# A change to a kernel

A Trainium2 kernel in Tile. Each change is traced through the code before it is run; then its result is given, and at the end why.

## The inputs

From the reference program:

~~~python
kernel_name = 'mk_xattn_ffn_d2_seqx_r4_0a30f8'
~~~

The reference program's inputs, by name, type and shape:

~~~text
x: float32 [16, 112, 256]
ctx_1024: float32 [16, 375, 256]
mask_BxS_bk1: bool [16, 112]
L0_xattn_Wq: float32 [256, 1024]
L0_xattn_Wk: float32 [256, 1024]
L0_xattn_Wv: float32 [256, 1024]
L0_xattn_Wo: float32 [1024, 256]
L0_xattn_bo: float32 [256]
L0_ffn_gate_w: float32 [2, 256]
L0_ffn_w1: float32 [2, 256, 1024]
L0_ffn_b1: float32 [2, 1024]
L0_ffn_w2: float32 [2, 1024, 256]
L0_ffn_b2: float32 [2, 256]
L0_ffn_sw1: float32 [256, 1024]
L0_ffn_sb1: float32 [1024]
L0_ffn_sw2: float32 [1024, 256]
L0_ffn_sb2: float32 [256]
L1_ffn_weight_int8: int8 [256, 256]
L1_ffn_weight_scale: float32 [256, 1]
L1_ffn_bias: float32 [256]
~~~

## The kernel

This version passes the check below.

~~~python
from contextlib import ExitStack
import concourse.bass as bass
import concourse.tile as tile
from concourse import bass_isa, mybir
from concourse._compat import with_exitstack
from concourse.masks import make_identity
F32 = mybir.dt.float32
I32 = mybir.dt.int32
BF16 = mybir.dt.bfloat16
I8 = mybir.dt.int8
U8 = mybir.dt.uint8
AF = mybir.ActivationFunctionType
ALU = mybir.AluOpType
AX = mybir.AxisListType
PSUM = bass.MemoryType.PSUM
P = 128
B, S, D = 16, 112, 256
SK = 375
KC, NKC = 125, 3
H, DH = 16, 64
INNER = H * DH
HID = 1024
DC = D // P
MC = INNER // P
FC = HID // P
GB = 2
NG = B // GB
GT = GB * S
EPS_LN = 1e-5
EPS_Q = 1e-5
NEG_BIG = 1e9
QSCALE = DH ** -0.5
ESCALE = D ** -0.5
ROUND = 1.5 * 2.0**23
UN = 4
UD = INNER // UN
WARM = 4
RSQRT_SEED = 0x5F3759DF
@with_exitstack
def tile_kernel(
    ctx: ExitStack,
    tc: tile.TileContext,
    x,
    ctx_in,
    mask_t,
    wq,
    wk,
    wv,
    wo,
    bo,
    gate_wt,
    w1,
    b1_t,
    w2,
    b2_t,
    sw1,
    sb1_t,
    sw2,
    sb2_t,
    wi8_t,
    wscale,
    bias,
    out,
):
    nc = tc.nc
    ctx.enter_context(tc.manual_schedule())
    wpool = ctx.enter_context(tc.tile_pool(name="weights", bufs=1))
    const = ctx.enter_context(tc.tile_pool(name="const", bufs=1))
    ctxp = ctx.enter_context(tc.tile_pool(name="ctx", bufs=6))
    tmp = ctx.enter_context(tc.tile_pool(name="tmp", bufs=2))
    small = ctx.enter_context(tc.tile_pool(name="small", bufs=4))
    first_att = ExitStack()
    awpool = first_att.enter_context(tc.tile_pool(name="att_weights", bufs=1))
    act = first_att.enter_context(tc.tile_pool(name="act", bufs=2))
    ps_sc = ctx.enter_context(tc.tile_pool(name="ps_sc", bufs=2, space=PSUM))
    ps_pp = ctx.enter_context(tc.tile_pool(name="ps_pp", bufs=1, space=PSUM))
    ps_pa = ctx.enter_context(tc.tile_pool(name="ps_pa", bufs=1, space=PSUM))
    ps_gen = ctx.enter_context(tc.tile_pool(name="ps_gen", bufs=2, space=PSUM))
    def gen(name):
        return ps_gen.tile([P, 512], F32, tag="gen", name=name)
    def turned(name):
        return ps_pp.tile([P, 512], F32, tag="pp", name=name)
    xall = const.tile([S, B, D], F32, tag="x", name="x")
    xs = [xall[:, b, :] for b in range(B)]
    ctx_nat = {}
    def load_ctx(b, again=False):
        t = ctxp.tile([KC, NKC, D], F32, tag="ctx_nat", name=f"ctx{b}_{int(again)}", bufs=3)
        nc.sync.dma_start(out=t, in_=ctx_in[b].rearrange("(c p) d -> p c d", p=KC))
        ctx_nat[b] = t
    def weight(src, name, dma, parts=1, pool=wpool):
        rows, cols = src.shape
        t = pool.tile([P, rows // P, cols], F32, tag=name, name=name)
        view = src.rearrange("(c p) n -> p c n", p=P)
        step = cols // parts
        for i in range(parts):
            sl = slice(i * step, (i + 1) * step)
            dma.dma_start(out=t[:, :, sl], in_=view[:, :, sl])
        return t
    t = ctxp.tile([KC, NKC, D], F32, tag="ctx_nat", name="ctx0_0", bufs=3)
    view = ctx_in[0].rearrange("(c p) d -> p c d", p=KC)
    nc.scalar.dma_start(out=t[:S], in_=view[:S])
    nc.sync.dma_start(out=xall[:, 0:2, :], in_=x[0:2].rearrange("b s d -> s b d"))
    nc.sync.dma_start(out=t[S:], in_=view[S:])
    ctx_nat[0] = t
    ones = const.tile([1, P], F32, tag="ones", name="ones")
    nc.vector.memset(ones, 1.0)
    nc.scalar.activation(ones[:, 0:1], ones[:, 1:2], AF.Identity)
    first_w = {
        n: awpool.tile([P, DC, INNER], F32, tag=n, name=n) for n in ("wk", "wq", "wv")
    }
    for k in range(UN):
        sl = slice(k * UD, (k + 1) * UD)
        for n, src, dma in (("wk", wk, nc.sync), ("wq", wq, nc.scalar), ("wv", wv, nc.sync)):
            dma.dma_start(
                out=first_w[n][:, :, sl], in_=src.rearrange("(c p) n -> p c n", p=P)[:, :, sl]
            )
        if k == 1:
            load_ctx(1)
    wk_sb, wq_sb, wv_sb = (first_w[n] for n in ("wk", "wq", "wv"))
    nc.sync.dma_start(out=xall[:, 2:4, :], in_=x[2:4].rearrange("b s d -> s b d"))
    wo_sb = weight(wo, "wo", nc.sync, 1, awpool)
    nc.sync.dma_start(out=xall[:, 4:, :], in_=x[4:].rearrange("b s d -> s b d"))
    sw1_sb = weight(sw1, "sw1", nc.sync)
    sw2_sb = weight(sw2, "sw2", nc.sync)
    w1_sb = [None, None]
    w2_sb = [None, None]
    for e in (1, 0):
        w1_sb[e] = weight(w1[e], f"w1_{e}", nc.sync)
        w2_sb[e] = weight(w2[e], f"w2_{e}", nc.sync)
    idle = tmp.tile([P, SK], F32, tag="e", name="idle", bufs=2)
    nc.vector.memset(idle, 0.0)
    pi = gen("pi")
    for _ in range(WARM):
        nc.tensor.matmul(pi[:, :SK], idle[:, :P], idle, start=True, stop=True)
    ident = const.tile([P, P], F32, tag="ident", name="ident")
    make_identity(nc, ident)
    def row_to_all(src, name):
        t = const.tile([S, D], F32, tag=name, name=name)
        nc.gpsimd.dma_start(out=t, in_=src.partition_broadcast(S))
        return t
    def small_const(src, name, dtype=F32):
        t = const.tile(list(src.shape), dtype, tag=name, name=name)
        nc.gpsimd.dma_start(out=t, in_=src)
        return t
    bo_bc = row_to_all(bo, "bo")
    gw_sb = small_const(gate_wt, "gate")
    b1_sb = small_const(b1_t, "b1")
    sb1_sb = small_const(sb1_t, "sb1")
    b2_sb = small_const(b2_t, "b2")
    sb2_sb = small_const(sb2_t, "sb2")
    mask_sb = small_const(mask_t, "mask", I32)
    ws_bc = row_to_all(wscale, "wscale")
    bias_bc = row_to_all(bias, "bias")
    wi8_sb = tmp.tile([P, DC, D // 4], I32, tag="m1", name="wi8")
    nc.gpsimd.dma_start(out=wi8_sb, in_=wi8_t.rearrange("(c p) n -> p c n", p=P))
    b2sum = const.tile([P, DC], F32, tag="b2sum", name="b2sum")
    negb = const.tile([S, B], F32, tag="negb", name="negb")
    wi_sb = const.tile([P, DC, D], BF16, tag="wi", name="wi")
    def late_constants():
        nc.vector.tensor_tensor(b2sum, b2_sb[:, 0, :], b2_sb[:, 1, :], ALU.add)
        nc.vector.tensor_tensor(b2sum, b2sum, sb2_sb, ALU.add)
        nc.vector.tensor_scalar(negb, mask_sb.bitcast(U8), 1.0, NEG_BIG, ALU.subtract, ALU.mult)
        nc.vector.tensor_copy(wi_sb, wi8_sb.bitcast(I8))
    def rsqrt(v, n, name):
        y = small.tile([S, n], F32, tag=f"rs_y{n}", name=f"y_{name}")
        t = small.tile([S, n], F32, tag=f"rs_t{n}", name=f"t_{name}")
        nc.vector.tensor_scalar(
            y.bitcast(I32), v.bitcast(I32), 1, None, ALU.logical_shift_right
        )
        nc.vector.tensor_scalar(
            y.bitcast(I32), y.bitcast(I32), -1.0, float(RSQRT_SEED), ALU.mult, ALU.add
        )
        w = small.tile([S, n], F32, tag=f"rs_w{n}", name=f"w_{name}")
        nc.vector.tensor_scalar(w, v, -0.5, None, ALU.mult)
        for _ in range(3):
            if n == 1:
                nc.vector.scalar_tensor_tensor(t, y, w, y, ALU.mult, ALU.mult)
            else:
                nc.vector.tensor_tensor(t, y, y, ALU.mult)
                nc.vector.tensor_tensor(t, t, w, ALU.mult)
            nc.vector.scalar_tensor_tensor(y, t, 1.5, y, ALU.add, ALU.mult)
        return y
    def stats(bs, name):
        n = len(bs)
        mv = small.tile([S, n, 2], F32, tag=f"mv{n}", name=f"mv_{name}")
        for i, b in enumerate(bs):
            st = small.tile([S, 6], F32, tag="bn", name=f"bn_{name}_{i}")
            nc.vector.bn_stats(st, xs[b])
            nc.vector.bn_aggr(mv[:, i, :], st)
        v = small.tile([S, n], F32, tag=f"var{n}", name=f"var_{name}")
        nc.vector.tensor_scalar(v, mv[:, :, 1], EPS_LN, None, ALU.add)
        return mv, rsqrt(v, n, name)
    def normalize(b, mv, rstd, i, name):
        xn = tmp.tile([S, D], F32, tag="xn", name=f"xn_{name}_{b}", bufs=4)
        nc.vector.tensor_scalar(
            xn, xs[b], mv[:, i, 0:1], rstd[:, i : i + 1], ALU.subtract, ALU.mult
        )
        return xn
    def transposed(dst, src, name):
        pt = gen(f"pt_{name}")
        for c in range(DC):
            nc.tensor.transpose(
                pt[:, c * S : (c + 1) * S], src[:, c * P : (c + 1) * P], ident[:S, :S]
            )
        nc.scalar.copy(dst, pt[:, : DC * S].rearrange("p (c s) -> p c s", c=DC))
    ctxT, kT, vv, qT, xT0 = {}, {}, {}, {}, {}
    def ctxT_part(b, dc):
        if dc == 0:
            ctxT[b] = ctxp.tile([P, DC, SK], F32, tag="ctxT", name=f"ctxT{b}")
        pt = gen(f"pc_{b}_{dc}")
        for c in range(NKC):
            nc.tensor.transpose(
                pt[:, c * KC : (c + 1) * KC],
                ctx_nat[b][:, c, dc * P : (dc + 1) * P],
                ident[:KC, :KC],
            )
        if b == 0:
            nc.scalar.copy(ctxT[b][:, dc, :], pt[:, :SK])
        else:
            nc.vector.tensor_copy(ctxT[b][:, dc, :], pt[:, :SK])
    def make_kT(b, m):
        pk = gen(f"pk_{b}_{m}")
        for dc in range(DC):
            nc.tensor.matmul(
                pk[:, :SK],
                wk_sb[:, dc, m * P : (m + 1) * P],
                ctxT[b][:, dc, :],
                start=(dc == 0),
                stop=(dc == DC - 1),
            )
        t = act.tile([P, SK], F32, tag="kT", name=f"kT_{b}_{m}", bufs=4)
        nc.scalar.copy(t, pk[:, :SK])
        kT[b, m] = t
    def make_v(b, k, cs):
        if cs[0] == 0:
            vv[b, k] = act.tile([KC, NKC, UD], F32, tag="v", name=f"v_{b}_{k}", bufs=2)
        pv = gen(f"pv_{b}_{k}_{cs[0]}")
        for n, c in enumerate(cs):
            for dc in range(DC):
                nc.tensor.matmul(
                    pv[:KC, n * UD : (n + 1) * UD],
                    ctxT[b][:, dc, c * KC : (c + 1) * KC],
                    wv_sb[:, dc, k * UD : (k + 1) * UD],
                    start=(dc == 0),
                    stop=(dc == DC - 1),
                )
        n = len(cs)
        nc.vector.tensor_copy(
            vv[b, k][:, cs[0] : cs[0] + n, :],
            pv[:KC, : n * UD].rearrange("p (c n) -> p c n", c=n),
        )
    norm0 = {}
    def q_norm(g):
        bs = range(g * GB, (g + 1) * GB)
        mv, rstd = stats(bs, f"l0_{g}")
        norm0[g] = [normalize(b, mv, rstd, i, "l0") for i, b in enumerate(bs)]
        for b in bs:
            nc.gpsimd.tensor_tensor(xs[b], xs[b], bo_bc, ALU.add)
    def q_turn(g, i):
        if i == 0:
            xT0[g] = act.tile([P, DC, GT], F32, tag="xT0", name=f"xT0_{g}", bufs=1)
        transposed(xT0[g][:, :, i * S : (i + 1) * S], norm0[g][i], f"x0_{g}_{i}")
    def make_q(g, m):
        pq = gen(f"pq_{g}_{m}")
        for dc in range(DC):
            nc.tensor.matmul(
                pq[:, :GT],
                wq_sb[:, dc, m * P : (m + 1) * P],
                xT0[g][:, dc, :],
                start=(dc == 0),
                stop=(dc == DC - 1),
            )
        t = act.tile([P, GT], F32, tag="qT", name=f"qT_{g}_{m}", bufs=MC + 2)
        if m % 2:
            nc.vector.tensor_scalar(t, pq[:, :GT], QSCALE, None, ALU.mult)
        else:
            nc.scalar.mul(t, pq[:, :GT], QSCALE)
        qT[g, m] = t
    probs, pTs, oT = {}, {}, {}
    soft = {}
    def scores(u):
        b, k = divmod(u, UN)
        g, i = divmod(b, GB)
        for j2 in range(2):
            m = 2 * k + j2
            sc = ps_sc.tile([P, 2, 512], F32, tag="sc", name=f"sc_{b}_{m}")
            for j in range(2):
                r = slice(j * DH, (j + 1) * DH)
                nc.tensor.matmul(
                    sc[:S, j, :SK],
                    qT[g, m][r, i * S : (i + 1) * S],
                    kT[b, m][r, :],
                    start=True,
                    stop=True,
                )
            nmax = small.tile([S, 2], F32, tag="nmax", name=f"nmax_{b}_{m}")
            nc.vector.tensor_reduce(nmax, sc[:S, :, :SK], AX.X, ALU.max, negate=True)
            soft[u, j2] = (sc, nmax)
        probs[u] = []
    def exps(u, j2):
        sc, nmax = soft.pop((u, j2))
        den = small.tile([S, 2], F32, tag="den", name=f"den_{u}_{j2}")
        for j in range(2):
            p = act.tile([S, SK], F32, tag="p", name=f"p_{u}_{j2}_{j}", bufs=8)
            nc.scalar.activation(
                p, sc[:S, j, :SK], AF.Exp, bias=nmax[:, j : j + 1], accum_out=den[:, j : j + 1]
            )
            probs[u].append(p)
        soft[u, j2] = den
    def divide(u, j2):
        den = soft.pop((u, j2))
        rden = small.tile([S, 2], F32, tag="rden", name=f"rden_{u}_{j2}")
        nc.vector.reciprocal(rden, den)
        for j in range(2):
            p = probs[u][2 * j2 + j]
            nc.gpsimd.tensor_scalar(p, p, rden[:, j : j + 1], None, ALU.mult)
    def probs_T(p, name, on_act, pool, tag, bufs):
        pt = turned(f"pp_{name}")
        for c in range(NKC):
            nc.tensor.transpose(
                pt[:KC, c * S : (c + 1) * S], p[:, c * KC : (c + 1) * KC], ident[:S, :S]
            )
        t = pool.tile([KC, NKC * S], F32, tag=tag, name=f"pT_{name}", bufs=bufs)
        if on_act:
            nc.scalar.copy(t, pt[:KC, : NKC * S])
        else:
            nc.vector.tensor_copy(t, pt[:KC, : NKC * S])
        return t
    def unit_T(u, h):
        b, k = divmod(u, UN)
        pTs[u, h] = probs_T(probs[u][h], f"{b}_{k}_{h}", h >= 2, act, "pT", 8)
    def weighted(u):
        b, k = divmod(u, UN)
        if k == 0:
            oT[b] = act.tile([P, MC, S], F32, tag="oT", name=f"oT_{b}")
        pa = ps_pa.tile([P, 512], F32, tag="pa", name=f"pa_{b}_{k}")
        for j2 in range(2):
            for c in range(NKC):
                for j in range(2):
                    h = 2 * j2 + j
                    nc.tensor.matmul(
                        pa[j * DH : (j + 1) * DH, j2 * S : (j2 + 1) * S],
                        vv[b, k][:, c, h * DH : (h + 1) * DH],
                        pTs[u, h][:, c * S : (c + 1) * S],
                        start=(c == 0),
                        stop=(c == NKC - 1),
                    )
        nc.vector.tensor_copy(
            oT[b][:, 2 * k : 2 * k + 2, :],
            pa[:, : 2 * S].rearrange("p (c s) -> p c s", c=2),
        )
    ffn_in, norm1 = {}, {}
    def attention_out(b):
        po = gen(f"po_{b}")
        for m in range(MC):
            nc.tensor.matmul(
                po[:S, :D], oT[b][:, m, :], wo_sb[:, m, :], start=(m == 0), stop=(m == MC - 1)
            )
        nc.vector.tensor_tensor(xs[b], po[:S, :D], xs[b], ALU.add)
        mv, rstd = stats([b], f"l1_{b}")
        norm1[b] = normalize(b, mv, rstd, 0, "l1")
    def ffn_turn(b):
        g, i = divmod(b, GB)
        if i == 0:
            ffn_in[g] = [
                tmp.tile([P, DC, GT], F32, tag=f"ffn_x{k}", name=f"ffn_x{k}_{g}") for k in range(2)
            ]
        xT, m1T = ffn_in[g]
        sl = slice(i * S, (i + 1) * S)
        xn = norm1[b]
        transposed(xT[:, :, sl], xn, f"x1_{b}")
    def gate(b):
        g, i = divmod(b, GB)
        xT, m1T = ffn_in[g]
        sl = slice(i * S, (i + 1) * S)
        xn = norm1[b]
        pg = gen(f"pg_{b}")
        for dc in range(DC):
            nc.tensor.matmul(
                pg[:S, :2], xT[:, dc, sl], gw_sb[:, dc, :], start=(dc == 0), stop=(dc == DC - 1)
            )
        gs = small.tile([S, 2], F32, tag="gs", name=f"gs_{b}")
        nc.vector.tensor_copy(gs, pg[:S, :2])
        second = small.tile([S, 1], F32, tag="second", name=f"second_{b}")
        nc.vector.tensor_tensor(second, gs[:, 1:2], gs[:, 0:1], ALU.is_gt)
        m1 = tmp.tile([S, D], F32, tag="m1", name=f"m1_{b}")
        nc.gpsimd.tensor_scalar(m1, xn, second, None, ALU.mult)
        norm1[b] = m1
    def ffn_turn_masked(b):
        g, i = divmod(b, GB)
        transposed(ffn_in[g][1][:, :, i * S : (i + 1) * S], norm1[b], f"m1_{b}")
    class Experts:
        def __init__(self, g):
            self.g, self.n, self.before = g, 0, None
            self.acc = None
            xT, m1T = ffn_in[g]
            self.steps = []
            for k, (src, wa, ba, wb) in enumerate(
                (
                    (xT, sw1_sb, sb1_sb, sw2_sb),
                    (m1T, w1_sb[1], b1_sb[:, 1, :], w2_sb[1]),
                    (xT, w1_sb[0], b1_sb[:, 0, :], w2_sb[0]),
                )
            ):
                self.steps += [(k, f, src, wa, ba, wb) for f in range(FC)]
        def second_layer(self, n, hT):
            _, f, _, _, _, wb = self.steps[n]
            for dc in range(DC):
                nc.tensor.matmul(
                    self.acc[:, dc, :GT],
                    wb[:, f, dc * P : (dc + 1) * P],
                    hT,
                    start=(n == 0),
                    stop=(n == len(self.steps) - 1),
                )
        def run(self, count):
            g = self.g
            if self.acc is None:
                self.acc = ps_sc.tile([P, 2, 512], F32, tag="sc", name=f"acc_{g}")
            for _ in range(count):
                n = self.n
                if n == len(self.steps):
                    return
                k, f, src, wa, ba, wb = self.steps[n]
                if k == 2 and f == 0:
                    xT, m1T = ffn_in[g]
                    nc.gpsimd.tensor_tensor(xT, xT, m1T, ALU.subtract)
                ph = gen(f"ph_{g}_{n}")
                for dc in range(DC):
                    nc.tensor.matmul(
                        ph[:, :GT],
                        wa[:, dc, f * P : (f + 1) * P],
                        src[:, dc, :],
                        start=(dc == 0),
                        stop=(dc == DC - 1),
                    )
                hT = tmp.tile([P, GT], F32, tag="hT", name=f"hT_{g}_{n}", bufs=3)
                if n % 2:
                    nc.vector.tensor_scalar(hT, ph[:, :GT], ba[:, f : f + 1], 0.0, ALU.add, ALU.max)
                else:
                    nc.scalar.activation(hT, ph[:, :GT], AF.Relu, bias=ba[:, f : f + 1])
                if self.before is not None:
                    self.second_layer(n - 1, self.before)
                self.before = hT
                self.n += 1
        def end(self):
            g = self.g
            self.second_layer(len(self.steps) - 1, self.before)
            yT = []
            for dc in range(DC):
                t = tmp.tile([P, GT], F32, tag="yT", name=f"yT_{g}_{dc}")
                nc.scalar.activation(t, self.acc[:, dc, :GT], AF.Identity, bias=b2sum[:, dc : dc + 1])
                yT.append(t)
            self.yT = yT
        def add(self):
            g, yT = self.g, self.yT
            for i in range(GB):
                b = g * GB + i
                py = gen(f"py_{b}")
                for dc in range(DC):
                    nc.tensor.transpose(
                        py[:S, dc * P : (dc + 1) * P], yT[dc][:, i * S : (i + 1) * S], ident
                    )
                nc.vector.tensor_tensor(xs[b], py[:S, :D], xs[b], ALU.add)
            mv, rstd = stats(range(g * GB, (g + 1) * GB), f"l2_{g}")
            for i in range(GB):
                norm2[g * GB + i] = normalize(g * GB + i, mv, rstd, i, "l2")
    norm2, xT2, es, rdens, aT = {}, {}, {}, {}, {}
    def second_1(b):
        xT2[b] = tmp.tile([P, DC, S], F32, tag="xT2", name=f"xT2_{b}")
        transposed(xT2[b], norm2[b], f"x2_{b}")
    def second_2(b):
        pe = gen(f"pe_{b}")
        for dc in range(DC):
            nc.tensor.matmul(
                pe[:S, :SK], xT2[b][:, dc, :], ctxT[b][:, dc, :], start=(dc == 0), stop=(dc == DC - 1)
            )
        e = tmp.tile([S, SK], F32, tag="e", name=f"e_{b}", bufs=2)
        nc.vector.tensor_scalar(e, pe[:S, :SK], ESCALE, negb[:, b : b + 1], ALU.mult, ALU.add)
        nmax = small.tile([S, 1], F32, tag="nmax2", name=f"nmax2_{b}")
        nc.vector.tensor_reduce(nmax, e, AX.X, ALU.max, negate=True)
        den = small.tile([S, 1], F32, tag="den2", name=f"den2_{b}")
        nc.scalar.activation(e, e, AF.Exp, bias=nmax, accum_out=den)
        rdens[b] = den
        es[b] = e
    def second_3(b):
        aT[b] = probs_T(es[b], f"l2_{b}", b % 2 == 0, tmp, "aT", 2)
    def second_4(b):
        pa = gen(f"pa2_{b}")
        for c in range(NKC):
            nc.tensor.matmul(
                pa[:S, :D],
                aT[b][:, c * S : (c + 1) * S],
                ctx_nat[b][:, c, :],
                start=(c == 0),
                stop=(c == NKC - 1),
            )
        rden = small.tile([S, 1], F32, tag="rden2", name=f"rden2_{b}")
        nc.vector.reciprocal(rden, rdens[b])
        nc.vector.scalar_tensor_tensor(xs[b], pa[:S, :D], rden, xs[b], ALU.mult, ALU.add)
    amax = const.tile([S, B], F32, tag="amax", name="amax")
    x3T = []
    def third(bs):
        mv, rstd = stats(bs, f"l3_{bs[0]}")
        rows = [normalize(b, mv, rstd, i, "l3") for i, b in enumerate(bs[:2])]
        for i, b in enumerate(bs):
            xn = rows[i]
            transposed(x3T[0][:, b, :, :], xn, f"x3_{b}")
            nc.vector.tensor_reduce(
                amax[:, b : b + 1], xn, AX.X, ALU.max, apply_absolute_value=True
            )
            nc.gpsimd.tensor_tensor(xs[b], xs[b], bias_bc, ALU.add)
            if i + 2 < len(bs):
                rows.append(normalize(bs[i + 2], mv, rstd, i + 2, "l3"))
    NU = B * UN
    extra = [[] for _ in range(NU + 8)]
    middle = [[] for _ in range(NU + 8)]
    def at(u, f, *a):
        extra[u].append((f, a))
    def mid(u, f, *a):
        middle[u].append((f, a))
    for b in range(B):
        u0 = b * UN
        if b + 1 < B:
            at(u0, ctxT_part, b + 1, 0)
            at(u0 + 1, ctxT_part, b + 1, 1)
        if b + 2 < B:
            at(u0 + 2, load_ctx, b + 2)
        at(u0 + UN + 1, attention_out, b)
        mid(u0 + UN + 2, ffn_turn, b)
        at(u0 + UN + 2, gate, b)
        mid(u0 + UN + 3, ffn_turn_masked, b)
    GU = GB * UN
    for g in range(NG - 1):
        at(g * GU + 2, q_norm, g + 1)
        for i in range(GB):
            mid(g * GU + 4, q_turn, g + 1, i)
        for k in range(UN):
            for m in (2 * k, 2 * k + 1):
                at((g + 1) * GU - UN + k, make_q, g + 1, m)
    for k in range(1, UN):
        for m in (2 * k, 2 * k + 1):
            mid(k - 1, make_q, 0, m)
    at(1, late_constants)
    experts = {}
    def block(g):
        experts[g] = Experts(g)
        experts[g].run(len(experts[g].steps))
        experts[g].end()
    def experts_add(g):
        experts[g].add()
    for g in range(NG - 2):
        u = (g + 1) * GU + UN - 1
        at(u, block, g)
        for i in range(GB):
            at(u, load_ctx, g * GB + i, True)
        mid(u + 1, experts_add, g)
        for i in range(GB):
            b = g * GB + i
            mid(u + 2 + i, second_1, b)
            at(u + 2 + i, second_2, b)
            mid(u + 3 + i, second_3, b)
            at(u + 3 + i, second_4, b)
    q_norm(0)
    for dc in range(DC):
        ctxT_part(0, dc)
    make_kT(0, 0)
    make_kT(0, 1)
    for i in range(GB):
        q_turn(0, i)
    for m in range(2):
        make_q(0, m)
    blocks = {(g + 1) * GU + UN - 1 for g in range(NG - 2)}
    def unit(u, work=None):
        nb, nk = divmod(u + 1, UN)
        vb, vk = divmod(u - 1, UN)
        has_s = u < NU
        has_k = u + 1 < NU
        has_p = 0 <= u - 1 < NU
        has_w = u >= 2 and u - 2 < NU
        after_block = u - 1 in blocks
        if has_w and after_block:
            weighted(u - 2)
        if has_s:
            scores(u)
            exps(u, 0)
            exps(u, 1)
        if has_w and not after_block:
            weighted(u - 2)
        if has_k:
            make_kT(nb, 2 * nk)
        if has_p:
            unit_T(u - 1, 0)
        if has_s:
            divide(u, 0)
        if has_p:
            make_v(vb, vk, (0, 1))
            unit_T(u - 1, 1)
        if has_s:
            divide(u, 1)
        for f, a in middle[u]:
            f(*a)
        if work:
            work()
        if has_k:
            make_kT(nb, 2 * nk + 1)
        if has_p:
            unit_T(u - 1, 2)
            make_v(vb, vk, (2,))
        if has_p and u in blocks:
            unit_T(u - 1, 3)
        for f, a in extra[u]:
            f(*a)
        if has_p and u not in blocks:
            unit_T(u - 1, 3)
    g6, g7 = NG - 2, NG - 1
    for i in range(GB):
        at(NU - 3, load_ctx, g6 * GB + i, True)
    for u in range(NU):
        unit(u)
    first = Experts(g6)
    for u in range(NU, NU + UN):
        unit(u, lambda: first.run(3))
        first.run(3)
    first.end()
    for i in range(GB):
        load_ctx(g7 * GB + i, True)
    first_att.close()
    fin = ctx.enter_context(tc.tile_pool(name="final", bufs=1))
    x3T.append(fin.tile([P, B, DC, S], F32, tag="x3T", name="x3T"))
    last = Experts(g7)
    b0 = g6 * GB
    early = list(range(0, B - 2 * GB))
    work = [
        lambda: third(early[0:4]),
        lambda: (third(early[4:8]), second_1(b0)),
        lambda: (second_2(b0), second_1(b0 + 1)),
        lambda: (second_2(b0 + 1), third(early[8:12])),
        lambda: (second_3(b0), second_3(b0 + 1)),
        lambda: (second_4(b0), second_4(b0 + 1)),
        lambda: third([b0, b0 + 1]),
    ]
    for n in range(8):
        last.run(3)
        if n == 0:
            first.add()
        if n < len(work):
            work[n]()
    last.end()
    last.add()
    b1 = g7 * GB
    for f in (second_1, second_2, second_3, second_4):
        for i in range(GB):
            f(b1 + i)
    third([b1, b1 + 1])
    amax1 = const.tile([S, 1], F32, tag="amax1", name="amax1")
    nc.vector.tensor_reduce(amax1, amax, AX.X, ALU.max)
    pm = gen("pm")
    nc.tensor.transpose(pm[:1, :S], amax1, ident[:S, :S])
    top = const.tile([1, 1], F32, tag="top", name="top")
    nc.vector.tensor_reduce(top, pm[:1, :S], AX.X, ALU.max)
    pb = gen("pb")
    nc.tensor.matmul(pb[:, :1], ones, top, start=True, stop=True)
    xscale = const.tile([P, 1], F32, tag="xscale", name="xscale")
    nc.vector.tensor_scalar(xscale, pb[:, :1], 1.0 / 127.0, EPS_Q, ALU.mult, ALU.max)
    rscale = const.tile([P, 1], F32, tag="rscale", name="rscale")
    nc.vector.reciprocal(rscale, xscale)
    wsx = fin.tile([S, 2, D], F32, tag="wsx", name="wsx")
    for j in range(2):
        nc.gpsimd.tensor_scalar(wsx[:, j, :], ws_bc, xscale[:S, :], None, ALU.mult)
    pfs = {}
    def quantized(pair):
        t = x3T[0][:, 2 * pair : 2 * pair + 2, :, :]
        nc.vector.tensor_scalar(t, t, rscale, 127.0, ALU.mult, ALU.min)
        nc.vector.tensor_scalar(t, t, -128.0, ROUND, ALU.max, ALU.add)
        xi = fin.tile([P, 2, DC, S], BF16, tag="xi", name=f"xi_{pair}", bufs=3)
        nc.scalar.add(xi, t, -ROUND)
        pf = gen(f"pf_{pair}")
        for j in range(2):
            for c in range(DC):
                nc.tensor.matmul(
                    pf[:S, j * D : (j + 1) * D],
                    xi[:, j, c, :],
                    wi_sb[:, c, :],
                    start=(c == 0),
                    stop=(c == DC - 1),
                )
        pfs[pair] = pf
    def stored(pair):
        y = fin.tile([S, 2, D], F32, tag="y", name=f"y_{pair}", bufs=3)
        nc.vector.tensor_tensor(
            y, pfs[pair][:S, : 2 * D].rearrange("p (j d) -> p j d", j=2), wsx, ALU.mult
        )
        nc.gpsimd.tensor_tensor(y, y, xall[:, 2 * pair : 2 * pair + 2, :], ALU.add)
        nc.sync.dma_start(
            out=out[2 * pair : 2 * pair + 2].rearrange("b s d -> s b d"), in_=y
        )
    for pair in range(B // 2 + 1):
        if pair < B // 2:
            quantized(pair)
        if pair > 0:
            stored(pair - 1)
def kernel(**inputs):
    import numpy as np
    import concourse.bacc as bacc
    from concourse.bass_utils import run_bass_kernel_spmd
    def columns(a, lead):
        a = a.reshape(*lead, -1, P)
        return np.moveaxis(a, -1, 0)
    a = {k: np.asarray(v) for k, v in inputs.items()}
    laid = {
        "x": a["x"],
        "ctx": a["ctx_1024"],
        "mask_t": a["mask_BxS_bk1"].T,
        "wq": a["L0_xattn_Wq"],
        "wk": a["L0_xattn_Wk"],
        "wv": a["L0_xattn_Wv"],
        "wo": a["L0_xattn_Wo"],
        "bo": a["L0_xattn_bo"],
        "gate_wt": columns(a["L0_ffn_gate_w"], (2,)).transpose(0, 2, 1),
        "w1": a["L0_ffn_w1"],
        "b1_t": columns(a["L0_ffn_b1"], (2,)),
        "w2": a["L0_ffn_w2"],
        "b2_t": columns(a["L0_ffn_b2"], (2,)),
        "sw1": a["L0_ffn_sw1"],
        "sb1_t": columns(a["L0_ffn_sb1"], ()),
        "sw2": a["L0_ffn_sw2"],
        "sb2_t": columns(a["L0_ffn_sb2"], ()),
        "wi8_t": a["L1_ffn_weight_int8"].T,
        "wscale": a["L1_ffn_weight_scale"].reshape(-1),
        "bias": a["L1_ffn_bias"],
    }
    nc = bacc.Bacc("TRN2", target_bir_lowering=False, num_devices=1)
    arrays, args = {}, []
    for name, v in laid.items():
        v = np.ascontiguousarray(v)
        if v.dtype.itemsize == 1:
            v = v.view(np.int32)
        arrays[f"in_{name}"] = v
        args.append(
            nc.dram_tensor(f"in_{name}", v.shape, mybir.dt.from_np(v.dtype), kind="ExternalInput").ap()
        )
    out = nc.dram_tensor("out_0", (B, S, D), F32, kind="ExternalOutput").ap()
    with tile.TileContext(nc) as tc:
        tile_kernel(tc, *args, out)
    r = run_bass_kernel_spmd(nc, [arrays], core_ids=[0])
    return r.results[0]["out_0"]
~~~

## The check

Each version is built for the chip and then run in the instruction-level simulator with its race detector on. The run must end, and the outputs must be finite and agree with the reference within bounds. A version can fail by a data race, a semaphore race, a deadlock, NaN or inf, wrong values, a read of memory that it has not written, or a refusal by the build. The simulator fills memory that was never written with NaN and refuses most reads of bytes that still belong to an earlier tile. Tile gives a tile its slot at its first write; tiles of one tag take their slots in the order in which the code first writes them, while other ready work may be reordered; a deadlock over slots is found when the kernel is built.

## Change 1, to the kernel above

~~~diff
--- before.py
+++ after.py
@@ -1,3 +1,4 @@
+from collections import deque
 from contextlib import ExitStack
 import concourse.bass as bass
 import concourse.tile as tile
@@ -74,8 +75,7 @@
     act = first_att.enter_context(tc.tile_pool(name="act", bufs=2))
     ps_sc = ctx.enter_context(tc.tile_pool(name="ps_sc", bufs=2, space=PSUM))
     ps_pp = ctx.enter_context(tc.tile_pool(name="ps_pp", bufs=1, space=PSUM))
-    ps_pa = ctx.enter_context(tc.tile_pool(name="ps_pa", bufs=1, space=PSUM))
-    ps_gen = ctx.enter_context(tc.tile_pool(name="ps_gen", bufs=2, space=PSUM))
+    ps_gen = ctx.enter_context(tc.tile_pool(name="ps_gen", bufs=3, space=PSUM))
     def gen(name):
         return ps_gen.tile([P, 512], F32, tag="gen", name=name)
     def turned(name):
@@ -161,41 +161,70 @@
         nc.vector.tensor_tensor(b2sum, b2sum, sb2_sb, ALU.add)
         nc.vector.tensor_scalar(negb, mask_sb.bitcast(U8), 1.0, NEG_BIG, ALU.subtract, ALU.mult)
         nc.vector.tensor_copy(wi_sb, wi8_sb.bitcast(I8))
-    def rsqrt(v, n, name):
-        y = small.tile([S, n], F32, tag=f"rs_y{n}", name=f"y_{name}")
+    waiting = deque()
+    def pump(count):
+        while waiting and count:
+            waiting.popleft()()
+            count -= 1
+    def later(f):
+        waiting.append(f)
+    def finish(key):
+        while key in open_chains:
+            waiting.popleft()()
+    open_chains = set()
+    def chain(key, steps):
+        open_chains.add(key)
+        steps = list(steps)
+        for f in steps[:-1]:
+            later(f)
+        def end():
+            steps[-1]()
+            open_chains.discard(key)
+        later(end)
+    def rsqrt(v, y, n, name):
         t = small.tile([S, n], F32, tag=f"rs_t{n}", name=f"t_{name}")
-        nc.vector.tensor_scalar(
-            y.bitcast(I32), v.bitcast(I32), 1, None, ALU.logical_shift_right
-        )
-        nc.vector.tensor_scalar(
-            y.bitcast(I32), y.bitcast(I32), -1.0, float(RSQRT_SEED), ALU.mult, ALU.add
-        )
         w = small.tile([S, n], F32, tag=f"rs_w{n}", name=f"w_{name}")
-        nc.vector.tensor_scalar(w, v, -0.5, None, ALU.mult)
+        steps = [
+            lambda: nc.vector.tensor_scalar(
+                y.bitcast(I32), v.bitcast(I32), 1, None, ALU.logical_shift_right
+            ),
+            lambda: nc.vector.tensor_scalar(
+                y.bitcast(I32), y.bitcast(I32), -1.0, float(RSQRT_SEED), ALU.mult, ALU.add
+            ),
+            lambda: nc.vector.tensor_scalar(w, v, -0.5, None, ALU.mult),
+        ]
         for _ in range(3):
             if n == 1:
-                nc.vector.scalar_tensor_tensor(t, y, w, y, ALU.mult, ALU.mult)
+                steps.append(lambda: nc.vector.scalar_tensor_tensor(t, y, w, y, ALU.mult, ALU.mult))
             else:
-                nc.vector.tensor_tensor(t, y, y, ALU.mult)
-                nc.vector.tensor_tensor(t, t, w, ALU.mult)
-            nc.vector.scalar_tensor_tensor(y, t, 1.5, y, ALU.add, ALU.mult)
-        return y
-    def stats(bs, name):
+                steps.append(lambda: nc.vector.tensor_tensor(t, y, y, ALU.mult))
+                steps.append(lambda: nc.vector.tensor_tensor(t, t, w, ALU.mult))
+            steps.append(
+                lambda: nc.vector.scalar_tensor_tensor(y, t, 1.5, y, ALU.add, ALU.mult)
+            )
+        return steps
+    normed = {}
+    def norm(bs, name):
         n = len(bs)
-        mv = small.tile([S, n, 2], F32, tag=f"mv{n}", name=f"mv_{name}")
+        mv = small.tile([S, n, 2], F32, tag=f"mv{n}", name=f"mv_{name}_{bs[0]}")
+        v = small.tile([S, n], F32, tag=f"var{n}", name=f"var_{name}_{bs[0]}")
+        y = small.tile([S, n], F32, tag=f"rs_y{n}", name=f"y_{name}_{bs[0]}")
+        steps = []
         for i, b in enumerate(bs):
-            st = small.tile([S, 6], F32, tag="bn", name=f"bn_{name}_{i}")
-            nc.vector.bn_stats(st, xs[b])
-            nc.vector.bn_aggr(mv[:, i, :], st)
-        v = small.tile([S, n], F32, tag=f"var{n}", name=f"var_{name}")
-        nc.vector.tensor_scalar(v, mv[:, :, 1], EPS_LN, None, ALU.add)
-        return mv, rsqrt(v, n, name)
-    def normalize(b, mv, rstd, i, name):
-        xn = tmp.tile([S, D], F32, tag="xn", name=f"xn_{name}_{b}", bufs=4)
-        nc.vector.tensor_scalar(
-            xn, xs[b], mv[:, i, 0:1], rstd[:, i : i + 1], ALU.subtract, ALU.mult
+            st = small.tile([S, 6], F32, tag="bn", name=f"bn_{name}_{b}")
+            steps.append(lambda st=st, b=b: nc.vector.bn_stats(st, xs[b]))
+            steps.append(lambda st=st, i=i: nc.vector.bn_aggr(mv[:, i, :], st))
+        steps.append(
+            lambda: nc.vector.tensor_scalar(v, mv[:, :, 1], EPS_LN, None, ALU.add)
         )
-        return xn
+        steps += rsqrt(v, y, n, f"{name}_{bs[0]}")
+        def rows(b, i):
+            xn = tmp.tile([S, D], F32, tag="xn", name=f"xn_{name}_{b}", bufs=4)
+            nc.vector.tensor_scalar(
+                xn, xs[b], mv[:, i, 0:1], y[:, i : i + 1], ALU.subtract, ALU.mult
+            )
+            normed[name, b] = xn
+        return steps + [lambda b=b, i=i: rows(b, i) for i, b in enumerate(bs)]
     def transposed(dst, src, name):
         pt = gen(f"pt_{name}")
         for c in range(DC):
@@ -218,7 +247,7 @@
             nc.scalar.copy(ctxT[b][:, dc, :], pt[:, :SK])
         else:
             nc.vector.tensor_copy(ctxT[b][:, dc, :], pt[:, :SK])
-    def make_kT(b, m):
+    def make_kT(b, m, on_act):
         pk = gen(f"pk_{b}_{m}")
         for dc in range(DC):
             nc.tensor.matmul(
@@ -229,7 +258,10 @@
                 stop=(dc == DC - 1),
             )
         t = act.tile([P, SK], F32, tag="kT", name=f"kT_{b}_{m}", bufs=4)
-        nc.scalar.copy(t, pk[:, :SK])
+        if on_act:
+            nc.scalar.copy(t, pk[:, :SK])
+        else:
+            nc.vector.tensor_copy(t, pk[:, :SK])
         kT[b, m] = t
     def make_v(b, k, cs):
         if cs[0] == 0:
@@ -249,17 +281,22 @@
             vv[b, k][:, cs[0] : cs[0] + n, :],
             pv[:KC, : n * UD].rearrange("p (c n) -> p c n", c=n),
         )
-    norm0 = {}
-    def q_norm(g):
-        bs = range(g * GB, (g + 1) * GB)
-        mv, rstd = stats(bs, f"l0_{g}")
-        norm0[g] = [normalize(b, mv, rstd, i, "l0") for i, b in enumerate(bs)]
-        for b in bs:
-            nc.gpsimd.tensor_tensor(xs[b], xs[b], bo_bc, ALU.add)
+    def q_norm(g, at_once=False):
+        bs = list(range(g * GB, (g + 1) * GB))
+        steps = norm(bs, "l0")
+        steps.append(
+            lambda: [nc.gpsimd.tensor_tensor(xs[b], xs[b], bo_bc, ALU.add) for b in bs]
+        )
+        chain(("l0", g), steps)
+        if at_once:
+            finish(("l0", g))
     def q_turn(g, i):
+        finish(("l0", g))
         if i == 0:
             xT0[g] = act.tile([P, DC, GT], F32, tag="xT0", name=f"xT0_{g}", bufs=1)
-        transposed(xT0[g][:, :, i * S : (i + 1) * S], norm0[g][i], f"x0_{g}_{i}")
+        transposed(
+            xT0[g][:, :, i * S : (i + 1) * S], normed["l0", g * GB + i], f"x0_{g}_{i}"
+        )
     def make_q(g, m):
         pq = gen(f"pq_{g}_{m}")
         for dc in range(DC):
@@ -328,12 +365,12 @@
         return t
     def unit_T(u, h):
         b, k = divmod(u, UN)
-        pTs[u, h] = probs_T(probs[u][h], f"{b}_{k}_{h}", h >= 2, act, "pT", 8)
+        pTs[u, h] = probs_T(probs[u][h], f"{b}_{k}_{h}", h >= 1, act, "pT", 8)
     def weighted(u):
         b, k = divmod(u, UN)
         if k == 0:
             oT[b] = act.tile([P, MC, S], F32, tag="oT", name=f"oT_{b}")
-        pa = ps_pa.tile([P, 512], F32, tag="pa", name=f"pa_{b}_{k}")
+        pa = gen(f"pa_{b}_{k}")
         for j2 in range(2):
             for c in range(NKC):
                 for j in range(2):
@@ -349,7 +386,7 @@
             oT[b][:, 2 * k : 2 * k + 2, :],
             pa[:, : 2 * S].rearrange("p (c s) -> p c s", c=2),
         )
-    ffn_in, norm1 = {}, {}
+    ffn_in, masked = {}, {}
     def attention_out(b):
         po = gen(f"po_{b}")
         for m in range(MC):
@@ -357,23 +394,19 @@
                 po[:S, :D], oT[b][:, m, :], wo_sb[:, m, :], start=(m == 0), stop=(m == MC - 1)
             )
         nc.vector.tensor_tensor(xs[b], po[:S, :D], xs[b], ALU.add)
-        mv, rstd = stats([b], f"l1_{b}")
-        norm1[b] = normalize(b, mv, rstd, 0, "l1")
+        chain(("l1", b), norm([b], "l1"))
     def ffn_turn(b):
         g, i = divmod(b, GB)
         if i == 0:
             ffn_in[g] = [
                 tmp.tile([P, DC, GT], F32, tag=f"ffn_x{k}", name=f"ffn_x{k}_{g}") for k in range(2)
             ]
-        xT, m1T = ffn_in[g]
-        sl = slice(i * S, (i + 1) * S)
-        xn = norm1[b]
-        transposed(xT[:, :, sl], xn, f"x1_{b}")
+        finish(("l1", b))
+        transposed(ffn_in[g][0][:, :, i * S : (i + 1) * S], normed["l1", b], f"x1_{b}")
     def gate(b):
         g, i = divmod(b, GB)
         xT, m1T = ffn_in[g]
         sl = slice(i * S, (i + 1) * S)
-        xn = norm1[b]
         pg = gen(f"pg_{b}")
         for dc in range(DC):
             nc.tensor.matmul(
@@ -384,11 +417,11 @@
         second = small.tile([S, 1], F32, tag="second", name=f"second_{b}")
         nc.vector.tensor_tensor(second, gs[:, 1:2], gs[:, 0:1], ALU.is_gt)
         m1 = tmp.tile([S, D], F32, tag="m1", name=f"m1_{b}")
-        nc.gpsimd.tensor_scalar(m1, xn, second, None, ALU.mult)
-        norm1[b] = m1
+        nc.gpsimd.tensor_scalar(m1, normed["l1", b], second, None, ALU.mult)
+        masked[b] = m1
     def ffn_turn_masked(b):
         g, i = divmod(b, GB)
-        transposed(ffn_in[g][1][:, :, i * S : (i + 1) * S], norm1[b], f"m1_{b}")
+        transposed(ffn_in[g][1][:, :, i * S : (i + 1) * S], masked[b], f"m1_{b}")
     class Experts:
         def __init__(self, g):
             self.g, self.n, self.before = g, 0, None
@@ -439,6 +472,7 @@
                     nc.vector.tensor_scalar(hT, ph[:, :GT], ba[:, f : f + 1], 0.0, ALU.add, ALU.max)
                 else:
                     nc.scalar.activation(hT, ph[:, :GT], AF.Relu, bias=ba[:, f : f + 1])
+                pump(1 + n % 2)
                 if self.before is not None:
                     self.second_layer(n - 1, self.before)
                 self.before = hT
@@ -462,13 +496,13 @@
                         py[:S, dc * P : (dc + 1) * P], yT[dc][:, i * S : (i + 1) * S], ident
                     )
                 nc.vector.tensor_tensor(xs[b], py[:S, :D], xs[b], ALU.add)
-            mv, rstd = stats(range(g * GB, (g + 1) * GB), f"l2_{g}")
             for i in range(GB):
-                norm2[g * GB + i] = normalize(g * GB + i, mv, rstd, i, "l2")
-    norm2, xT2, es, rdens, aT = {}, {}, {}, {}, {}
+                chain(("l2", g * GB + i), norm([g * GB + i], "l2"))
+    xT2, es, rdens, aT = {}, {}, {}, {}
     def second_1(b):
         xT2[b] = tmp.tile([P, DC, S], F32, tag="xT2", name=f"xT2_{b}")
-        transposed(xT2[b], norm2[b], f"x2_{b}")
+        finish(("l2", b))
+        transposed(xT2[b], normed["l2", b], f"x2_{b}")
     def second_2(b):
         pe = gen(f"pe_{b}")
         for dc in range(DC):
@@ -500,18 +534,17 @@
         nc.vector.scalar_tensor_tensor(xs[b], pa[:S, :D], rden, xs[b], ALU.mult, ALU.add)
     amax = const.tile([S, B], F32, tag="amax", name="amax")
     x3T = []
+    def third_norm(bs):
+        chain(("l3", bs[0]), norm(bs, "l3"))
     def third(bs):
-        mv, rstd = stats(bs, f"l3_{bs[0]}")
-        rows = [normalize(b, mv, rstd, i, "l3") for i, b in enumerate(bs[:2])]
-        for i, b in enumerate(bs):
-            xn = rows[i]
-            transposed(x3T[0][:, b, :, :], xn, f"x3_{b}")
+        finish(("l3", bs[0]))
+        for b in bs:
+            transposed(x3T[0][:, b, :, :], normed["l3", b], f"x3_{b}")
+        for b in bs:
             nc.vector.tensor_reduce(
-                amax[:, b : b + 1], xn, AX.X, ALU.max, apply_absolute_value=True
+                amax[:, b : b + 1], normed["l3", b], AX.X, ALU.max, apply_absolute_value=True
             )
             nc.gpsimd.tensor_tensor(xs[b], xs[b], bias_bc, ALU.add)
-            if i + 2 < len(bs):
-                rows.append(normalize(bs[i + 2], mv, rstd, i + 2, "l3"))
     NU = B * UN
     extra = [[] for _ in range(NU + 8)]
     middle = [[] for _ in range(NU + 8)]
@@ -527,9 +560,10 @@
         if b + 2 < B:
             at(u0 + 2, load_ctx, b + 2)
         at(u0 + UN + 1, attention_out, b)
-        mid(u0 + UN + 2, ffn_turn, b)
-        at(u0 + UN + 2, gate, b)
-        mid(u0 + UN + 3, ffn_turn_masked, b)
+        at(u0 + UN + 2, ffn_turn, b)
+        mid(u0 + UN + 3, gate, b)
+        if b % GB < GB - 1:
+            at(u0 + UN + 3, ffn_turn_masked, b)
     GU = GB * UN
     for g in range(NG - 1):
         at(g * GU + 2, q_norm, g + 1)
@@ -545,6 +579,8 @@
     experts = {}
     def block(g):
         experts[g] = Experts(g)
+        experts[g].run(4)
+        ffn_turn_masked(g * GB + GB - 1)
         experts[g].run(len(experts[g].steps))
         experts[g].end()
     def experts_add(g):
@@ -561,11 +597,11 @@
             at(u + 2 + i, second_2, b)
             mid(u + 3 + i, second_3, b)
             at(u + 3 + i, second_4, b)
-    q_norm(0)
+    q_norm(0, True)
     for dc in range(DC):
         ctxT_part(0, dc)
-    make_kT(0, 0)
-    make_kT(0, 1)
+    make_kT(0, 0, True)
+    make_kT(0, 1, True)
     for i in range(GB):
         q_turn(0, i)
     for m in range(2):
@@ -587,30 +623,36 @@
             exps(u, 1)
         if has_w and not after_block:
             weighted(u - 2)
+        pump(2)
         if has_k:
-            make_kT(nb, 2 * nk)
+            make_kT(nb, 2 * nk, False)
         if has_p:
             unit_T(u - 1, 0)
         if has_s:
             divide(u, 0)
+        pump(2)
         if has_p:
             make_v(vb, vk, (0, 1))
             unit_T(u - 1, 1)
+        pump(3)
+        for f, a in middle[u]:
+            f(*a)
         if has_s:
             divide(u, 1)
-        for f, a in middle[u]:
-            f(*a)
         if work:
             work()
+        pump(3)
         if has_k:
-            make_kT(nb, 2 * nk + 1)
+            make_kT(nb, 2 * nk + 1, True)
         if has_p:
             unit_T(u - 1, 2)
             make_v(vb, vk, (2,))
+        pump(3)
         if has_p and u in blocks:
             unit_T(u - 1, 3)
         for f, a in extra[u]:
             f(*a)
+            pump(1)
         if has_p and u not in blocks:
             unit_T(u - 1, 3)
     g6, g7 = NG - 2, NG - 1
@@ -619,6 +661,7 @@
     for u in range(NU):
         unit(u)
     first = Experts(g6)
+    first.run(2)
     for u in range(NU, NU + UN):
         unit(u, lambda: first.run(3))
         first.run(3)
@@ -629,29 +672,37 @@
     fin = ctx.enter_context(tc.tile_pool(name="final", bufs=1))
     x3T.append(fin.tile([P, B, DC, S], F32, tag="x3T", name="x3T"))
     last = Experts(g7)
-    b0 = g6 * GB
-    early = list(range(0, B - 2 * GB))
+    last.run(1)
+    first.add()
+    last.run(3)
+    ffn_turn_masked(B - 1)
+    b0, b1 = g6 * GB, g7 * GB
+    early = [list(range(2 * i, 2 * i + 2)) for i in range((B - 2 * GB) // 2)]
     work = [
-        lambda: third(early[0:4]),
-        lambda: (third(early[4:8]), second_1(b0)),
+        lambda: (second_1(b0), third_norm(early[0])),
         lambda: (second_2(b0), second_1(b0 + 1)),
-        lambda: (second_2(b0 + 1), third(early[8:12])),
-        lambda: (second_3(b0), second_3(b0 + 1)),
-        lambda: (second_4(b0), second_4(b0 + 1)),
-        lambda: third([b0, b0 + 1]),
+        lambda: (third(early[0]), third_norm(early[1])),
+        lambda: (second_3(b0), second_2(b0 + 1)),
+        lambda: (third(early[1]), second_4(b0), third_norm(early[2])),
+        lambda: second_3(b0 + 1),
+        lambda: (third(early[2]), second_4(b0 + 1), third_norm(early[3])),
+        lambda: (third(early[3]), third_norm([b0, b0 + 1])),
+        lambda: third_norm(early[4]),
+        lambda: (third([b0, b0 + 1]), third_norm(early[5])),
+        lambda: third(early[4]),
+        lambda: third(early[5]),
     ]
-    for n in range(8):
-        last.run(3)
-        if n == 0:
-            first.add()
-        if n < len(work):
-            work[n]()
+    for f in work:
+        last.run(2 if f is not work[0] else 1)
+        f()
+    last.run(len(last.steps))
     last.end()
     last.add()
-    b1 = g7 * GB
+    pump(len(waiting))
     for f in (second_1, second_2, second_3, second_4):
         for i in range(GB):
             f(b1 + i)
+    third_norm([b1, b1 + 1])
     third([b1, b1 + 1])
     amax1 = const.tile([S, 1], F32, tag="amax1", name="amax1")
     nc.vector.tensor_reduce(amax1, amax, AX.X, ALU.max)
~~~

### Trace

1. Hunks in the diff's order.
   - `deque` is imported.
   - Pool `ps_pa` is removed and `ps_gen` goes from 2 to 3 buffers.
   - `rsqrt`, `stats` and `normalize` become step lists in `norm`, queued through `chain`, `pump` and `finish`. Tags touched: `mv`, `var`, `rs_*`, `bn`, `xn` (4 buffers).
   - `make_kT` gets `on_act`.
   - `q_norm` and `q_turn` use the queue.
   - `unit_T` copies on ACT for h >= 1, and `weighted` takes its `pa` from `gen`.
   - `attention_out`, `ffn_turn` and `gate` use `normed` and `masked`; `ffn_turn_masked` reads `masked[b]`.
   - `Experts.run` pumps, `add` queues l2 chains, and `third` is split from `third_norm`.
   - The schedule moves `ffn_turn`, `gate` and `ffn_turn_masked`, and `block` gains a masked turn after `run(4)`.
   - `unit` gets pumps and runs `middle` before `divide(u, 1)`.
   - The tail gets `first.run(2)`, a new `last` sequence and a new `work` list.

2. PSUM space. `sc` is [P, 2, 512] F32, 4 KiB, so 2 banks times 2 buffers is 4. `pp` is 1 and `gen` is 3. The total is 8 banks of 2 KiB, which is what the Trainium skill gives per partition. It fits exactly.

3. Does `pa` in `gen` hold a slot too long? `weighted` writes it and evacuates it with `nc.vector.tensor_copy(oT[b]...)` in the same call. No other `gen` tile is written between, so the ring only advances.

4. Late binding in the closures. The per-row lambdas bind `st=st, b=b` and `b=b, i=i`; the rsqrt lambdas use `t, w, y`, local to each call. `end` closes over that call's own `steps`. Every step therefore sees its own tiles.

5. Can chains interleave and reuse a small tile too early? `waiting` is one FIFO: `chain` appends and both `pump` and `finish` use `popleft`. One chain ends before the next starts. `finish` stops once `end` discards the key. The 4-buffer small tags see one chain at a time.

6. Is `xs[b]` changed before a queued norm reads it? For l0 the bias add is the last step of its own chain. `finish(("l0", g))` in `q_turn` precedes `make_q` and the much later `attention_out`. For l1, `ffn_turn` finishes the chain before any expert work. For l2, `second_1` finishes it before `second_4` writes `xs[b]`. For l3, `third` finishes it before adding `bias_bc`. The orders hold.

7. `xn` has 4 slots; can a queued write need a slot whose reader comes later? In a period of 8 units the first writes go l0, l0 (read by unit 8g+4), l2, l2 (read at 8g+5 and 8g+6), l1 even (read last by `gate` at 8g+7), l1 odd (read at 8g+11). The tile four places after l0 is l1 even or odd, after 8g+5; the one four after the second l2 is the next l0, queued at 8g+10. In the tail, `third(early[k])` precedes the pair two places on. Each earlier reader is issued first, so no slot cycle appears.

8. Who now writes the masked half of `m1T`? Formerly every b had `mid(u0 + UN + 3, ffn_turn_masked, b)`. Now the line is guarded by `if b % GB < GB - 1:`, with GB = 2, so only even b pass: 0, 2, ..., 14. Odd b must be turned elsewhere.

9. Odd b, first trip: `block(0)` runs in extra of unit 11. `gate(1)` is in middle of unit 4+4+3 = 11, earlier in the same unit. `run(4)` does n = 0 to 3 on `xT`, then `ffn_turn_masked(1)` writes columns 112:224, and n = 8 reads `m1T`. Correct. Middle trip, g = 3: unit 35, b = 7, u0 = 28, `gate` at 35. The same order holds. The last block comes from `range(NG - 2)` with NG = 8, so g = 5 and b = 11.

10. The remaining odd b are 13 and 15. The tail has `last.run(3)` followed by `ffn_turn_masked(B - 1)`, which is b = 15. By then `last` has run 1 + 3 = 4 steps, below n = 8, so g = 7 is served.

11. Is b = 13 served? Group 6 has no `block`. Its tail code is `first = Experts(g6)`, the added `first.run(2)`, then `unit(u, lambda: first.run(3))` and `first.run(3)` for u = 64 to 67, then `first.end()`. None calls `ffn_turn_masked`. `gate(13)` at unit 59 still makes `masked[13]`, but nothing transposes it. The call set is {even b}, {1, 3, 5, 7, 9, 11}, {15}; 13 is absent.

12. What does `first` read? The tile `ffn_x1_6` is [P, 2, 224]. `ffn_turn_masked(12)` at unit 55 writes `[:, :, 0:112]` only. `first` stands at n = 2 before unit 64 and at n = 8 after it. In unit 65, n = 8 has `src = m1T`, and its matmul takes `src[:, dc, :]`, all 224 columns, so columns 112:224 are read. The tag has 2 buffers, so `ffn_x1_6` takes a slot used by an earlier group, in rotation group 4's. Those columns still hold that earlier tile's bytes and were never written under the new tile. The simulator refuses such a read. At n = 16, `nc.gpsimd.tensor_tensor(xT, xT, m1T, ALU.subtract)` would read them again.

13. Remaining places. `make_kT` with `on_act` False copies PSUM to SBUF on VectorE, which the Trainium skill permits. `divide(u, 1)` after `middle` still precedes `unit_T(u, 2)` in the next unit. `first.run(2)` needs `ffn_turn(13)`, in extra of unit 58, which is there. After unit 63 no `scores` take `sc`, so `acc_6` has room. Nothing fails earlier.

14. Weighing. No space, slot or ordering fault was found ahead of the run. The missing `ffn_turn_masked(13)` is certain on every schedule: half of group 6's masked input is read without a write. The forecast is a refused read of stale bytes at the ninth expert step of group 6; NaN or wrong values would only follow if that read were let through.

Verdict before the run: it reads memory that it has not written, or goes out of bounds (chance of passing: 3 in 100).

### Result

The version read memory that it had not written, or went out of bounds.

~~~text
RuntimeError: Attempt to read data for sbuf tensor ffn_x1_6_7969 (id: 1607) accessed memory that's potentially conflicting with
  - ffn_x1_4_5611 (line 402, id: 1135)
~~~

## Trying a fix

Steps 11 and 12 found this. The message's `ffn_x1_6` is group 6's `m1T`, and `ffn_x1_4` is the earlier tile on its slot. The repair must supply `ffn_turn_masked(13)` after `gate(13)` and before `first` reaches n = 8; the place after `first.run(2)` mirrors `block`.

~~~diff
--- before.py
+++ after.py
@@ -663,4 +663,5 @@
     first = Experts(g6)
     first.run(2)
+    ffn_turn_masked(g6 * GB + GB - 1)
     for u in range(NU, NU + UN):
         unit(u, lambda: first.run(3))
~~~

The call writes columns 112:224 of `ffn_x1_6` before unit 64, and `first` first reads them in unit 65. `masked[13]` exists since unit 59, and `m1_15` is written at unit 67. The extra `gen` tile takes one of `ps_gen`'s 3 buffers, so no bank is added, and it is evacuated at once. Every b is now turned once. The remaining risk is a second fault in the tail's rewritten order, which the first run never reached; its `xn` ring holds when recounted. Chance of passing: 90 in 100.

The patched version passed the check.

The run confirms the one-line patch in the simulator; the patched version was not run on a chip. It cures the fault, because the missing write now happens before its reads. It adds no wait beyond those of the turn itself and gives up no part of the change or intended overlap. By the code, letting b = 13 through the guard `if b % GB < GB - 1:` would also serve (not run): that call falls in extra of unit 59, after `gate(13)` in middle.

## Why change 1 failed

The rule, from the check above and the message, is that the simulator refuses most reads of bytes that still belong to an earlier tile, this one included: each column that an expert step reads must first be written under the new tile. In the passing kernel, `mid(u0 + UN + 3, ffn_turn_masked, b)` for every b protected these reads. By the code, a chip would be harmed too: group 4's masked rows would enter batch 13's experts and the `ALU.subtract` on `xT` (not run).

The trace in hindsight. The forecast was right, and by the real cause. Steps 11 and 12 decided it, and both hold: the first lists the calls, the second foresees the refused read and the rotation onto group 4, which the message settles. Recounted: u0 = 52 puts `gate(13)` in unit 59, `last` stands at 4 when batch 15 is turned, and PSUM is 4 + 1 + 3 = 8 banks. The patched version's pass agrees with steps 5 to 7 on the queue and the `xn` ring, in the simulator only. The trace named no second fault, and the run of the patched version showed none.

To carry over. When a per-batch call is moved from one uniform schedule into separate group paths, list the index of every call and compare it with the full range, especially for a group handled by neither the loop nor the last tail.
